# A change to a kernel

A Trainium2 kernel in raw Bass. Each change is traced through the code before it is run; then its result is given, and at the end why.

## The inputs

From the reference program:

~~~python
kernel_name = 'mk_metaformer_d1_conv_nchw384_r4_fc019b'
~~~

The reference program's inputs, by name, type and shape:

~~~text
x: float32 [1, 96, 48, 48]
L0_conv_w_qkv: float32 [288, 96]
L0_conv_b_qkv: float32 [288]
L0_conv_w_dw: float32 [288, 1, 3, 3]
L0_conv_b_dw: float32 [288]
L0_conv_w_proj: float32 [96, 96]
L0_conv_b_proj: float32 [96]
L0_conv_temperature: float32 [8, 1, 1]
L0_conv_a1: float32 [1]
L0_conv_a2: float32 [1]
L0_conv_a3: float32 [1]
L0_conv_a4: float32 [1]
L0_ffn_gate_w: float32 [96, 4]
L0_ffn_gate_b: float32 [4]
L0_ffn_w1: float32 [4, 96, 384]
L0_ffn_b1: float32 [4, 384]
L0_ffn_w2: float32 [4, 384, 96]
L0_ffn_b2: float32 [4, 96]
~~~

## The kernel

This version passes the check below. Parts that the changes do not touch are left out, as marked.

~~~python
import concourse.bass as bass
from concourse import mybir
from contextlib import ExitStack
F32 = mybir.dt.float32
F32R = mybir.dt.float32r
BF16 = mybir.dt.bfloat16
I32 = mybir.dt.int32
ALU = mybir.AluOpType
ACT = mybir.ActivationFunctionType
AX = mybir.AxisListType
C = 96
C1 = C + 1
IMG = 48
TOK = IMG * IMG
POOL = IMG // 2
PIX = POOL * POOL
PAD = POOL + 2
HEADS = 8
DH = C // HEADS
KEEP = (DH // 2, DH * 2 // 3, DH * 3 // 4, DH * 4 // 5)
CUTS = tuple(sorted(set(KEEP)))
NK = len(CUTS)
E = 4
HID = 4 * C
HT = HID // 128
NH = E * HT
BR = 5
BPX = BR * POOL
BLOCKS = (BPX,) * 4 + (PIX - 4 * BPX,)
NB = len(BLOCKS)
PH = 4
CH = PH * BPX
NT = NB * PH
NPAIR = NH // 2
LAG = 2
HB = 3
BANK = 512
HP = PIX // 2
TB = PIX // C
COLS = NB * CH
XW = C + E
P_QKV = 0
P_PROJ = P_QKV + 3 * C
P_PG = P_PROJ + C
P_PN = P_PG + E
P_GATE = P_PN + C1
P_DW = P_GATE + E
P_BDW = P_DW + 27
P_TEMP = P_BDW + 3
P_A = P_TEMP + 1
P_B2 = P_A + 4
P_END = P_B2 + E
K_ID = 0
K_BLK = K_ID + 128
K_THR = K_BLK + C
K_CEN = K_THR + DH * DH
K_GTHR = K_CEN + C
K_BG = K_GTHR + E * E
K_END = K_BG + E
S_RSQ = 0
S_NEG = S_RSQ + NT
S_EPS1 = S_NEG + NT
S_EPS2 = S_EPS1 + NT
S_GUARD = S_EPS2 + NT
S_END = S_GUARD + 2
LN1_GROUPS = (0, PH, 2 * PH, NT)
XT_PIECES = (0, 4, 8, 14, NT)
Q, K, V = 0, 1, 2
QKV_ORDER = ((Q, 0), (K, 0), (V, 0), (Q, 1), (K, 1), (V, 1), (Q, 2), (Q, 3), (K, 2), (Q, 4), (K, 3), (K, 4),
             (V, 2), (V, 3), (V, 4))
QKV_BANKS = (0, 1, 2, 6, 7)
QK_TURNS = {Q: (1, 2), K: (0, 5)}
XG_CUTS = (0, 3, 6, 8, 12, 17, NT)
V_EARLY = 6
V_ROWS = (0, BR, POOL // 2)
WHOLE = (0, 1, 2, 3)
KEPT = 4
R_MAGIC = 1596536000.0
R_C0 = 1.6056
R_K = 0.375 ** 0.5
IDLE_START = 16
def projected(g, c):
    return QKV_ORDER.index((g, c)) + 1
def owner(k):
    return ((0, 1, 2, 0) if k < 3 * PH else (1, 1, 2, 2))[k % PH]
def owner2(k):
    return ((0, 1, 2, 0) if k < 2 * PH else (1, 2, 1, 2) if k < 3 * PH else (0, 1, 2, 2))[k % PH]
def owned(k, who, of):
    return sum(of(i) == who for i in range(k + 1))
def splits(n):
    return sum(i not in WHOLE for i in range(n + 1))
def finished(q):
    return tuple(e for e in range(E) if (HT * e + HT - 1) // 2 == q)
def build(nc, x, xt, par, b1, w1, w2, const, scratch, out):
    ctx = ExitStack()
    with ctx:
        def sb(name, shape, dt=F32):
            return ctx.enter_context(nc.sbuf_tensor(name, shape, dt))
        def sem(name):
            return ctx.enter_context(nc.semaphore(name))
        psum = ctx.enter_context(nc.psum_tensor("psum", [128, 8 * BANK], F32))
        def bank(b, rows=C, cols=BANK, at=0):
            return psum[0:rows, b * BANK + at:b * BANK + at + cols]
        xs = sb("xs", [C, COLS])
        pars = sb("pars", [C1, P_END])
        cst = sb("cst", [128, K_END])
        ident = cst[:, K_ID:K_ID + 128]
        steps = sb("steps", [128, S_END])
        idle_b = sb("idle_b", [128, BANK], BF16)
        w1s = sb("w1s", [C1, E * HID])
        w1_hi = sb("w1_hi", [C1, E * HID], F32R)
        w1_lo = sb("w1_lo", [C1, E * HID], F32R)
        w2s = sb("w2s", [128, NH * C])
        w2_hi = sb("w2_hi", [128, NH * C], F32R)
        w2_lo = sb("w2_lo", [128, NH * C], F32R)
        xte = sb("xte", [BPX, NT * C])
        x2t = sb("x2t", [BPX, NT * C])
        xnt = sb("xnt", [BPX, NT * C])
        g1 = sb("g1", [C, E])
        stats = sb("stats", [BPX, NT * 6])
        mv = sb("mv", [BPX, NT * 2])
        rs = {n: sb("rs_" + n, [BPX, NT]) for n in ("v", "nv", "s", "t", "u", "y", "z", "w", "r", "nmr")}
        xn = sb("xn", [C1, COLS])
        xn_hi = sb("xn_hi", [C1, COLS], F32R)
        xn_lo = sb("xn_lo", [C1, COLS], F32R)
        pooled = sb("pooled", [C, 3 * PAD * PAD])
        diag = sb("diag", [C, 18 * C])
        qkc = sb("qkc", [C, 2 * PIX])
        qkt = sb("qkt", [C, 2 * PIX])
        vc = sb("vc", [C, PIX])
        rqt = sb("rqt", [C, 1])
        warm = sb("warm", [C, 1])
        sqj = sb("sqj", [C, PIX])
        ssq = sb("ssq", [C, 3])
        rn = {n: sb("rn_" + n, [C, 2]) for n in ("v", "nv", "s", "t", "u", "y", "z", "w", "r")}
        aw = sb("aw", [C, NK])
        rblk = sb("rblk", [C, C])
        sc_blk = sb("sc_blk", [C, C])
        sc = sb("sc", [C, DH])
        nmax = sb("nmax", [C, 1])
        ex = sb("ex", [C, DH])
        dif = sb("dif", [C, DH * DH])
        rank = sb("rank", [C, DH])
        kept = sb("kept", [C, NK * DH])
        ksum = sb("ksum", [C, NK])
        coef = sb("coef", [C, NK])
        scaled = sb("scaled", [C, NK * DH])
        att = sb("att", [C, DH])
        att_blk = sb("att_blk", [C, C])
        att_t = sb("att_t", [C, C])
        go = sb("go", [C1, NB * BPX])
        pr = sb("pr", [C, PIX])
        gs = sb("gs", [BPX, NT * E])
        gm = sb("gm", [BPX, NT])
        gth = sb("gth", [BPX, NT * E])
        gnum = sb("gnum", [BPX, NT * E])
        gden = sb("gden", [BPX, NT * E])
        gex = sb("gex", [BPX, NT * E])
        gdif = sb("gdif", [BPX, NT * E * E])
        grank = sb("grank", [BPX, NT * E])
        gsum = sb("gsum", [BPX, 2 * NT])
        gate = sb("gate", [BPX, NT * E])
        gate_t = sb("gate_t", [NT * E, BPX])
        gb = sb("gb", [C, (NB - 1) * E * CH])
        hf = sb("hf", [128, HB * 2 * CH])
        h_hi = sb("h_hi", [128, HB * 2 * CH], F32R)
        h_lo = sb("h_lo", [128, HB * 2 * CH], F32R)
        y0 = pooled
        xt_in = [sem(f"xt_in{i}") for i in range(len(XT_PIECES) - 1)]
        x_in, par_in, ident_in, cst_in, w1_in, w2_in = (
            sem(n) for n in ("x_in", "par_in", "ident_in", "cst_in", "w1_in", "w2_in"))
        dve_chain = sem("dve_chain")
        idle_set, border_set, xn_left, xn_right, go_one, hl_rows = (
            sem(n) for n in ("idle_set", "border_set", "xn_left", "xn_right", "go_one", "hl_rows"))
        g1_done, g1_copied, g2_done, g2_copied = (sem(n) for n in ("g1_done", "g1_copied", "g2_done", "g2_copied"))
        diag_set = sem("diag_set")
        w_hi, w_lo = sem("w_hi"), sem("w_lo")
        ln1_stats, ln1_rstd = sem("ln1_stats"), sem("ln1_rstd")
        normed = [sem(f"normed_{n}") for n in ("dve", "act", "pool")]
        turned, xn_ready = sem("turned"), sem("xn_ready")
        qkv_done, pool_done = sem("qkv_done"), sem("pool_done")
        vconv_done, v_half = sem("vconv_done"), sem("v_half")
        kconv_done, k_ready, q_first, q_tap, v_first, v_tap = (
            sem(n) for n in ("kconv_done", "k_ready", "q_first", "q_tap", "v_first", "v_tap"))
        aw_copied, aw_set = sem("aw_copied"), sem("aw_set")
        q_squared, k_squared, rk_done, spread_done = (
            sem(n) for n in ("q_squared", "k_squared", "rk_done", "spread_done"))
        qkt_done, qkt_copied, score_done = sem("qkt_done"), sem("qkt_copied"), sem("score_done")
        nmax_done, exp_done, att_ready, att_turned, att_copied = (
            sem(n) for n in ("nmax_done", "exp_done", "att_ready", "att_turned", "att_copied"))
        xg_done = sem("xg_done")
        av_done, go_done, proj_done, proj_copied = (
            sem(n) for n in ("av_done", "go_done", "proj_done", "proj_copied"))
        x2p_done, x2t_added, ln2_stats, ln2_rstd = (
            sem(n) for n in ("x2p_done", "x2t_added", "ln2_stats", "ln2_rstd"))
        normed2 = [sem(f"normed2_{n}") for n in ("dve", "act", "pool")]
        turned2, xn2_hi, xn2_lo = sem("turned2"), sem("xn2_hi"), sem("xn2_lo")
        gs_read = sem("gs_read")
        gs_done, tanh_done, gate_done, gate_turned, gate_copied, gate_out = (
            sem(n) for n in ("gs_done", "tanh_done", "gate_done", "gate_turned", "gate_copied", "gate_out"))
        gb_in = [sem(f"gb_in{c}") for c in range(NB)]
        l1_done, gelu_done, h_split, l2_done = (sem(n) for n in ("l1_done", "gelu_done", "h_split", "l2_done"))
        last_l1, last_gelu, last_split = sem("last_l1"), sem("last_gelu"), sem("last_split")
        y0_done, kept_gated, y_gated = sem("y0_done"), sem("kept_gated"), sem("y_gated")
        acc = [sem(f"acc{c}") for c in range(NB)]
        out_done = sem("out_done")
        block = ctx.enter_context(nc.Block())
        def padded(g):
            return pooled[:, g * PAD * PAD:(g + 1) * PAD * PAD].rearrange("p (a b) -> p a b", b=PAD)
        def tap(g, t, b):
            dy, dx = divmod(t, 3)
            r = b * POOL // 2 + dy
            return padded(g)[:, r:r + POOL // 2, dx:dx + POOL]
        def tap_all(g, t):
            dy, dx = divmod(t, 3)
            return padded(g)[:, dy:dy + POOL, dx:dx + POOL]
        def grid(ap):
            return ap.rearrange("p (a b) -> p a b", b=POOL)
        def half(ap, b, base=0):
            return ap[:, base + b * HP:base + (b + 1) * HP]
        def cols(ap, c, n=CH):
            return ap[:, c * n:(c + 1) * n]
        def phases(ap, c):
            return ap.rearrange("p (y n) -> p y n", y=PH)[:, :, 0:BLOCKS[c]]
        def block_of(ap, c):
            return phases(cols(ap, c), c)
        def out_of(b, c, rows=C):
            return phases(bank(b, rows, CH), c)
        def two_banks(b, c):
            return psum[:, b * BANK:(b + 2) * BANK].rearrange("p (j n) -> p j n", n=BANK)[:, :, 0:CH].rearrange(
                "p j (y n) -> p j y n", y=PH)[:, :, :, 0:BLOCKS[c]]
        def pair_of(ap, n):
            return cols(ap, n % HB, 2 * CH).rearrange("p (j y n) -> p j y n", j=2, y=PH)[:, :, :, 0:BLOCKS[n // NPAIR]]
        def by_tile(t, e=E):
            return t[:, :].rearrange("p (t e) -> p t e", e=e)
        def per_expert(t):
            return t.unsqueeze(2).broadcast_to([BPX, NT, E])
        def turn_bank(c):
            return (3, 5)[c % 2]
        def turn_bank2(c):
            return 6 + (c - 1) % 2 if c else 5
        def spread_gates(c):
            return cols(gb, c, E * CH) if c < NB - 1 else xn[0:C, 0:E * CH]
        def slot(g):
            return cols(qkt if g < KEPT else qkc, g % 2)
        def gates_of(c, e):
            return spread_gates(c).rearrange("p (y e n) -> p y e n", y=PH, e=E)[:, :, e, 0:BLOCKS[c]]
        @block.sync
        def _(sp):
            for i, (a, b) in enumerate(zip(XT_PIECES, XT_PIECES[1:])):
                sp.dma_start(xte[:, a * C:b * C], xt[:, a * C:b * C]).then_inc(xt_in[i], 16)
            sp.wait_ge(xt_in[1], 16)
            sp.dma_start(xs[:, :], x).then_inc(x_in, 16)
            sp.dma_start(w1s[0:C, :].rearrange("p (e h) -> p e h", e=E),
                         w1.rearrange("e d h -> d e h")).then_inc(w1_in, 16)
            sp.dma_start(w1s[C:C1, :], b1).then_inc(w1_in, 16)
            sp.dma_start(w2s[:, :].rearrange("p (j d) -> p j d", d=C),
                         w2.rearrange("e (t p) d -> p (e t) d", p=128)).then_inc(w2_in, 16)
            sp.wait_ge(gate_copied, 1)
            sp.dma_start(scratch, gate_t[:, :]).then_inc(gate_out, 16)
            sp.wait_ge(gate_out, 16)
            for c in range(NB):
                rows = scratch[c * PH * E:(c + 1) * PH * E, :].rearrange("a b -> (a b)")
                sp.dma_start(spread_gates(c), rows.unsqueeze(0).broadcast_to([C, E * CH])).then_inc(gb_in[c], 16)
            for c in range(NB):
                sp.wait_ge(acc[c], E + 1)
                sp.dma_start(out[:, c * CH:(c + 1) * CH], cols(xs, c)).then_inc(out_done, 16)
            sp.wait_ge(out_done, 16 * NB)
        @block.gpsimd
        def _(pool):
            def diagonal(i, g, t):
                w = P_DW + 9 * g + t
                pool.tensor_scalar(diag[:, i * C:(i + 1) * C], ident[0:C, 0:C], pars[0:C, w:w + 1], None,
                                   ALU.mult).then_inc(diag_set, 1)
            def normalise(k, src, done):
                pool.tensor_scalar(xnt[:, k * C:(k + 1) * C], src[:, k * C:(k + 1) * C], rs["r"][:, k:k + 1],
                                   rs["nmr"][:, k:k + 1], ALU.mult, ALU.add).then_inc(done[2], 1)
            def w1_low(i):
                s = slice(i * HID, (i + 1) * HID)
                pool.wait_ge(w_hi, i + 1)
                pool.tensor_tensor(w1_lo[:, s], w1s[:, s], w1_hi[:, s].bitcast(F32), ALU.subtract).then_inc(w_lo, 1)
            pool.memset(xn[C:C1, 0:COLS // 2], 1.0).then_inc(xn_left, 1)
            pool.memset(pooled[:, :], 0.0).then_inc(border_set, 1)
            pool.wait_ge(xn_left, 1)
            pool.memset(go[:, :], 1.0).then_inc(go_one, 1)
            pool.wait_ge(ln1_rstd, 1)
            normalise(2, xte, normed)
            pool.wait_ge(ident_in, 16)
            pool.wait_ge(par_in, 32)
            for t in range(3):
                diagonal(t, K, t)
            pool.wait_ge(ln1_rstd, 2)
            normalise(6, xte, normed)
            for t in range(3, 9):
                diagonal(t, K, t)
            pool.wait_ge(ln1_rstd, 3)
            for k in range(2 * PH, NT):
                if owner(k) == 2:
                    normalise(k, xte, normed)
            for i in range(E):
                w1_low(i)
            for t in range(9):
                diagonal(9 + t, V, t)
            pool.tensor_copy(aw[:, :], pars[0:C, P_A:P_A + NK]).then_inc(aw_copied, 1)
            for i, kk in enumerate(KEEP[NK:]):
                j = CUTS.index(kk)
                pool.wait_ge(aw_copied, i + 1)
                pool.tensor_tensor(aw[:, j:j + 1], aw[:, j:j + 1], pars[0:C, P_A + NK + i:P_A + NK + i + 1],
                                   ALU.add).then_inc(aw_set, 1)
            pool.wait_ge(att_ready, 1)
            pool.wait_ge(w_hi, E + 1)
            for i in range(E):
                s = slice(i * HT * C, (i + 1) * HT * C)
                pool.tensor_tensor(w2_lo[:, s], w2s[:, s], w2_hi[:, s].bitcast(F32), ALU.subtract).then_inc(w_lo, 1)
            pool.wait_ge(ln2_rstd, 1)
            normalise(2, x2t, normed2)
            pool.wait_ge(ln2_rstd, 2)
            for k in range(PH, NT):
                if owner2(k) == 2:
                    normalise(k, x2t, normed2)
        @block.scalar
        def _(act):
            act.dma_start(cst[:, 0:K_BLK], const[:, 0:K_BLK]).then_inc(ident_in, 16)
            act.dma_start(pars[0:C, :], par[0:C, :]).then_inc(par_in, 16)
            act.dma_start(pars[C:C1, :], par[C:C1, :]).then_inc(par_in, 16)
            act.dma_start(cst[:, K_BLK:K_END], const[:, K_BLK:K_END]).then_inc(cst_in, 16)
            def normalise(k, src, done):
                act.activation(xnt[:, k * C:(k + 1) * C], src[:, k * C:(k + 1) * C], ACT.Identity,
                               scale=rs["r"][:, k:k + 1], bias=rs["nmr"][:, k:k + 1]).then_inc(done[1], 1)
            def take(c):
                act.wait_ge(turned, c + 1)
                act.activation(block_of(xn, c)[0:C], out_of(turn_bank(c), c), ACT.Copy).then_inc(xn_ready, 1)
            def w1_high(i):
                s = slice(i * HID, (i + 1) * HID)
                act.activation(w1_hi[:, s], w1s[:, s], ACT.Copy).then_inc(w_hi, 1)
            act.wait_ge(ln1_rstd, 1)
            normalise(1, xte, normed)
            take(0)
            act.wait_ge(ln1_rstd, 2)
            normalise(5, xte, normed)
            take(1)
            act.wait_ge(g1_done, 1)
            act.activation(g1[:, :], bank(4, cols=E, at=NT * E), ACT.Copy).then_inc(g1_copied, 1)
            act.wait_ge(g2_done, 1)
            act.activation(pars[0:C1, P_PG:P_PG + E], bank(5, rows=C1, cols=E), ACT.Copy).then_inc(g2_copied, 1)
            act.wait_ge(ln1_rstd, 3)
            normalise(9, xte, normed)
            normalise(12, xte, normed)
            normalise(13, xte, normed)
            take(2)
            normalise(16, xte, normed)
            normalise(17, xte, normed)
            take(3)
            take(4)
            act.wait_ge(w1_in, 32)
            for i in range(E):
                w1_high(i)
            def conv_bias(g):
                return pars[0:C, P_BDW + g:P_BDW + g + 1]
            def tap_weight(g, t):
                return pars[0:C, P_DW + 9 * g + t:P_DW + 9 * g + t + 1]
            def k_evict(b):
                act.wait_ge(kconv_done, b + 1)
                act.activation(half(qkc, b, PIX), bank((3, 5)[b], cols=HP), ACT.Identity,
                               bias=conv_bias(K)).then_inc(k_ready, 1)
            def turn_copy(g, b, at):
                act.wait_ge(qkt_done, at)
                act.activation(half(qkt, b, g * PIX), bank(QK_TURNS[g][b], cols=HP), ACT.Copy).then_inc(qkt_copied, 1)
            def k_square(b):
                act.wait_ge(k_ready, b + 1)
                act.activation(half(sqj, b), half(qkc, b, PIX), ACT.Square, accum_out=ssq[:, 1 + b:2 + b]).then_inc(
                    k_squared, 1)
            act.wait_ge(pool_done, projected(Q, NB - 1))
            act.activation(grid(qkc[:, 0:PIX]), tap_all(Q, 0), ACT.Identity, scale=tap_weight(Q, 0),
                           bias=conv_bias(Q)).then_inc(q_first, 1)
            act.wait_ge(xn_left, 1)
            act.wait_ge(xn_right, 1)
            act.activation(xn_hi[C:C1, :], xn[C:C1, :], ACT.Copy).then_inc(hl_rows, 1)
            act.activation(xn_lo[C:C1, :], xn[C:C1, :], ACT.Copy, scale=0.0).then_inc(hl_rows, 1)
            act.wait_ge(w2_in, 16)
            act.activation(w2_hi[:, :], w2s[:, :], ACT.Copy).then_inc(w_hi, 1)
            k_evict(0)
            k_square(0)
            act.wait_ge(pool_done, projected(V, NB - 1))
            act.activation(grid(half(vc, 1)), tap(V, 0, 1), ACT.Identity, scale=tap_weight(V, 0),
                           bias=conv_bias(V)).then_inc(v_first, 1)
            act.wait_ge(q_tap, 8)
            act.wait_ge(k_squared, 1)
            act.activation(sqj[:, :], qkc[:, 0:PIX], ACT.Square, accum_out=ssq[:, 0:1]).then_inc(q_squared, 1)
            turn_copy(K, 0, 1)
            turn_copy(Q, 0, 2)
            turn_copy(Q, 1, 3)
            act.wait_ge(q_squared, 1)
            act.wait_ge(kconv_done, 2)
            act.activation(half(sqj, 1), bank(5, cols=HP), ACT.Square, bias=conv_bias(K),
                           accum_out=ssq[:, 2:3]).then_inc(k_squared, 1)
            k_evict(1)
            turn_copy(K, 1, 4)
            act.wait_ge(nmax_done, 1)
            act.activation(ex[:, :], sc[:, :], ACT.Exp, bias=nmax[:, 0:1]).then_inc(exp_done, 1)
            act.activation(warm[:, :], ssq[:, 0:1], ACT.Gelu)
            act.wait_ge(go_one, 1)
            def attended(b, i, j):
                act.wait_ge(av_done, b + 1)
                act.activation(go[0:C, i:j], bank((0, 2, 1)[b], cols=j - i), ACT.Gelu).then_inc(go_done, 1)
            def v_evict(i):
                act.wait_ge(vconv_done, i + 1)
                at, to = V_ROWS[i] * POOL, V_ROWS[i + 1] * POOL
                act.activation(vc[:, at:to], bank((7, 6)[i], cols=to - at), ACT.Identity, bias=conv_bias(V)).then_inc(
                    v_half, 1)
            v_evict(0)
            v_evict(1)
            attended(0, 0, BPX)
            attended(1, BPX, HP)
            attended(2, HP, PIX)
            def p_copy(b):
                act.wait_ge(proj_done, b + 1)
                act.activation(half(pr, b), bank((3, 6)[b], cols=HP), ACT.Copy).then_inc(proj_copied, 1)
            def take2(c):
                act.wait_ge(turned2, c + 1)
                act.activation(block_of(xn_hi, c)[0:C], out_of(turn_bank2(c), c), ACT.Copy).then_inc(xn2_hi, 1)
            def gelu(n):
                act.wait_ge(l1_done, n + 1)
                if n >= HB:
                    act.wait_ge(l2_done, 2 * (n - HB + 1))
                src = two_banks(n % 2 * 2, n // NPAIR)
                if n not in WHOLE:
                    act.activation(pair_of(h_hi, n), src, ACT.Gelu)
                act.activation(pair_of(hf, n), src, ACT.Gelu).then_inc(gelu_done, 1)
            def last_gelus(n):
                act.wait_ge(l2_done, 2 * (n - HB + 1))
                for j in range(2):
                    act.wait_ge(last_l1, j + 1)
                    src = two_banks(n % 2 * 2, n // NPAIR)[:, j]
                    act.activation(pair_of(h_hi, n)[:, j], src, ACT.Gelu)
                    act.activation(pair_of(hf, n)[:, j], src, ACT.Gelu).then_inc(last_gelu, 1)
            def keep(e):
                act.wait_ge(l2_done, HT * (e + 1))
                act.activation(cols(y0, e), bank(4 + e % 2, cols=CH), ACT.Identity,
                               bias=pars[0:C, P_B2 + e:P_B2 + e + 1]).then_inc(y0_done, 1)
            act.wait_ge(ln2_rstd, 1)
            normalise(1, x2t, normed2)
            take2(0)
            p_copy(0)
            p_copy(1)
            gelu(0)
            gelu(1)
            gelu(2)
            act.wait_ge(ln2_rstd, 2)
            for k in range(PH, NT):
                if owner2(k) == 1:
                    normalise(k, x2t, normed2)
            gelu(3)
            keep(0)
            act.wait_ge(gs_done, 1)
            act.activation(gth[:, :], gs[:, :], ACT.Tanh, scale=0.5).then_inc(tanh_done, 1)
            gelu(4)
            keep(1)
            take2(1)
            gelu(5)
            act.wait_ge(gate_turned, 1)
            act.activation(gate_t[:, :], bank(7, NT * E, BPX), ACT.Copy).then_inc(gate_copied, 1)
            gelu(6)
            keep(2)
            take2(2)
# ... lines 466 to 477 left out
        def _(dve):
            marks = [0]
            def mark(ins):
                marks[0] += 1
                ins.then_inc(dve_chain, 1)
                return marks[0]
            def need(n):
                dve.wait_ge(dve_chain, n)
# ... lines 486 to 522 left out
            def moments(z, which):
                return mv[:, :].rearrange("p (t k) -> p t k", k=2)[:, z, which]
            def less_mean(z, done):
                dve.scalar_tensor_tensor(rs["nmr"][:, z], moments(z, 0), -1.0, rs["r"][:, z], ALU.mult,
                                         ALU.mult).then_inc(done, 1)
            def stats1(k):
                if k in XT_PIECES:
                    dve.wait_ge(xt_in[XT_PIECES.index(k)], 16)
                dve.bn_stats(stats[:, k * 6:(k + 1) * 6], xte[:, k * C:(k + 1) * C]).then_inc(ln1_stats, 1)
            def moments1(k):
                dve.wait_ge(ln1_stats, k + 1)
                return mark(dve.bn_aggr(mv[:, 2 * k:2 * k + 2], stats[:, k * 6:(k + 1) * 6]))
            def normalise(k, src, done):
                dve.tensor_scalar(xnt[:, k * C:(k + 1) * C], src[:, k * C:(k + 1) * C], mv[:, 2 * k:2 * k + 1],
                                  rs["r"][:, k:k + 1], ALU.subtract, ALU.mult).then_inc(done[0], 1)
# ... lines 538 to 542 left out
            def group(i):
                return range(LN1_GROUPS[i], LN1_GROUPS[i + 1])
            def root1(i):
                for k in group(i):
                    n = moments1(k)
                need(n)
                z = slice(LN1_GROUPS[i], LN1_GROUPS[i + 1])
                return rsqrt(rs, z, BPX, moments(z, 1), S_EPS1, ALU.add), z
            def pool_block(n):
                g, c = QKV_ORDER[n]
                dve.wait_ge(qkv_done, n + 1)
                rows = BLOCKS[c] // POOL
                dve.tensor_reduce(padded(g)[:, 1 + BR * c:1 + BR * c + rows, 1:1 + POOL],
                                  out_of(QKV_BANKS[n % 5], c).rearrange("p y (a b) -> p a b y", b=POOL),
                                  AX.X, ALU.max).then_inc(pool_done, 1)
# ... lines 558 to 599 left out
            def v_add_tap(t):
                w = pars[0:C, P_DW + 9 * V + t:P_DW + 9 * V + t + 1]
                if t == 1:
                    dve.wait_ge(v_first, 1)
                    dve.wait_ge(pool_done, projected(V, NB - 1))
                else:
                    dve.wait_ge(v_tap, t - 1)
                o = grid(half(vc, 1))
                dve.scalar_tensor_tensor(o, tap(V, t, 1), w, o, ALU.mult, ALU.add).then_inc(v_tap, 1)
# ... lines 609 to 650 left out
            def add_x(c):
                dve.wait_ge(x2p_done, 1 if c == 0 else 2)
                p = bank(7, BPX, C, at=c * XW).unsqueeze(1).broadcast_to([BPX, PH, C])
                dve.tensor_tensor(cols(x2t, c, PH * C).rearrange("p (y n) -> p y n", y=PH), p,
                                  cols(xte, c, PH * C).rearrange("p (y n) -> p y n", y=PH),
                                  ALU.add).then_inc(x2t_added, 1)
            def stats2(k):
                dve.wait_ge(x2t_added, k // PH + 1)
                dve.bn_stats(stats[:, k * 6:(k + 1) * 6], x2t[:, k * C:(k + 1) * C]).then_inc(ln2_stats, 1)
            def moments2(k):
                dve.wait_ge(ln2_stats, k + 1)
                return mark(dve.bn_aggr(mv[:, 2 * k:2 * k + 2], stats[:, k * 6:(k + 1) * 6]))
            def low2(c):
                dve.wait_ge(xn2_hi, c + 1)
                dve.tensor_tensor(block_of(xn_lo, c)[0:C], out_of(turn_bank2(c), c),
                                  block_of(xn_hi, c)[0:C].bitcast(F32), ALU.subtract).then_inc(xn2_lo, 1)
# ... lines 667 to 733 left out
            def add_residual(c):
                p = pr[:, c * BPX:c * BPX + BLOCKS[c]].unsqueeze(1).broadcast_to([C, PH, BLOCKS[c]])
                dve.tensor_tensor(block_of(xs, c), block_of(xs, c), p, ALU.add).then_inc(acc[c], 1)
            def split(n):
                if n in WHOLE:
                    return
                dve.wait_ge(gelu_done, n + 1)
                dve.tensor_tensor(pair_of(h_lo, n), pair_of(hf, n), pair_of(h_hi, n).bitcast(F32),
                                  ALU.subtract).then_inc(h_split, 1)
            def last_splits(n):
                for j in range(2):
                    dve.wait_ge(last_gelu, j + 1)
                    dve.tensor_tensor(pair_of(h_lo, n)[:, j], pair_of(hf, n)[:, j],
                                      pair_of(h_hi, n)[:, j].bitcast(F32), ALU.subtract).then_inc(last_split, 1)
            def weigh(c, e):
                dve.wait_ge(gb_in[c], 16)
                g = c * E + e
                if g < KEPT:
                    dve.wait_ge(y0_done, g + 1)
                    dve.tensor_tensor(phases(slot(g), c), phases(cols(y0, g), c), gates_of(c, e),
                                      ALU.mult).then_inc(kept_gated, 1)
                else:
                    dve.wait_ge(l2_done, c * NH + (e + 1) * HT)
                    dve.scalar_tensor_tensor(phases(slot(g), c), out_of(4 + e % 2, c), pars[0:C, P_B2 + e:P_B2 + e + 1],
                                             gates_of(c, e), ALU.add, ALU.mult).then_inc(y_gated, 1)
            def add_expert(c, e):
                g = c * E + e
                if g < KEPT:
                    dve.wait_ge(kept_gated, g + 1)
                else:
                    dve.wait_ge(y_gated, g - KEPT + 1)
                dve.wait_ge(acc[c], e + 1)
                dve.tensor_tensor(block_of(xs, c), block_of(xs, c), phases(slot(g), c), ALU.add).then_inc(acc[c], 1)
            low2(1)
            split(4)
            split(5)
            dve.wait_ge(x_in, 16)
            dve.wait_ge(xg_done, 1)
            dve.wait_ge(proj_copied, 2)
            for c in range(2):
                add_residual(c)
            last = NB * NPAIR - 1
            for n in range(NPAIR, last + 1):
                c, p = divmod(n, NPAIR)
                if n == last:
                    last_splits(n)
                else:
                    split(n)
                if n == 6:
                    low2(2)
                    add_residual(2)
                if n == 7:
                    add_residual(3)
                    add_residual(4)
                if n == 9:
                    low2(3)
                if n == 11:
                    low2(4)
                d, q = divmod(n - LAG, NPAIR)
                for e in finished(q) if d else ():
                    weigh(d, e)
                if 9 <= n <= 12:
                    weigh(0, n - 9)
                for e in finished(q) if d else ():
                    add_expert(d, e)
                if 9 <= n <= 12:
                    add_expert(0, n - 9)
            for q in range(NPAIR - LAG, NPAIR):
                for e in finished(q):
                    weigh(NB - 1, e)
                    add_expert(NB - 1, e)
        @block.tensor
        def _(pe):
            def idle(n, b):
                for _ in range(n):
                    pe.matmul(bank(b, 128), idle_b[:, 0:128], idle_b[:, :], start=True, stop=True)
            def three(o, w_h, w_l, m_h, m_l, start=True, stop=True, low=None):
                pe.matmul(o, w_h, m_h, start=start, stop=False)
                pe.matmul(o, w_l, m_h, start=False, stop=False)
                if low:
                    pe.wait_ge(*low)
                return pe.matmul(o, w_h, m_l, start=False, stop=stop)
            def turn(c):
                if c >= 2:
                    pe.wait_ge(xn_ready, c - 1)
                n = BLOCKS[c]
                for y in range(PH):
                    k = c * PH + y
                    pe.wait_ge(normed[owner(k)], owned(k, owner(k), owner))
                    ins = pe.transpose(bank(turn_bank(c), cols=n, at=y * BPX), xnt[0:n, k * C:(k + 1) * C],
                                       ident[0:n, 0:n])
                ins.then_inc(turned, 1)
            def x_scores(i):
                for k in range(XG_CUTS[i], XG_CUTS[i + 1]):
                    ins = pe.matmul(bank(4, BPX, E, at=k * E), xs[:, k * BPX:(k + 1) * BPX], g1[:, :], start=True,
                                    stop=True)
                return ins
            def k_convolve(b, a, z):
                if a == 0 and b == 0:
                    pe.wait_ge(xn_ready, NB)
                    pe.wait_ge(pool_done, projected(K, 2))
                elif a == 0:
                    pe.wait_ge(pool_done, projected(K, NB - 1))
                for t in range(a, z):
                    pe.wait_ge(diag_set, t + 1)
                    ins = pe.matmul(bank((3, 5)[b], cols=HP), diag[:, t * C:(t + 1) * C], tap(K, t, b),
                                    start=(t == 0), stop=(t == 8))
                if z == 9:
                    ins.then_inc(kconv_done, 1)
            def v_convolve(i, a, z):
                at, to = V_ROWS[i], V_ROWS[i + 1]
                if a == 0:
                    pe.wait_ge(pool_done, projected(V, NB - 1))
                for t in range(a, z):
                    dy, dx = divmod(t, 3)
                    pe.wait_ge(diag_set, 9 + t + 1)
                    ins = pe.matmul(bank((7, 6)[i], cols=(to - at) * POOL), diag[:, (9 + t) * C:(10 + t) * C],
                                    padded(V)[:, at + dy:to + dy, dx:dx + POOL], start=(t == 0), stop=(t == 8))
                if z == 9:
                    ins.then_inc(vconv_done, 1)
            def project_qkv(n):
                g, c = QKV_ORDER[n]
                pe.wait_ge(xn_ready, c + 1)
                if n >= 5:
                    pe.wait_ge(pool_done, n - 4)
                pe.matmul(out_of(QKV_BANKS[n % 5], c), pars[0:C1, P_QKV + g * C:P_QKV + (g + 1) * C], block_of(xn, c),
                          start=True, stop=True).then_inc(qkv_done, 1)
            pe.wait_ge(idle_set, 1)
            idle(IDLE_START, 3)
            pe.wait_ge(ident_in, 16)
            turn(0)
            idle(2, 0)
            pe.wait_ge(par_in, 32)
            pe.wait_ge(xn_left, 1)
            pe.wait_ge(xn_right, 1)
            for n in range(3):
                project_qkv(n)
            turn(1)
            pe.wait_ge(cst_in, 16)
            pe.matmul(bank(4, cols=E, at=NT * E), cst[0:C, K_CEN:K_CEN + C], pars[0:C, P_GATE:P_GATE + E], start=True,
                      stop=True).then_inc(g1_done, 1)
            for n in range(3, 6):
                project_qkv(n)
            pe.wait_ge(g1_copied, 1)
            pe.matmul(bank(5, rows=C1, cols=E), pars[0:C, P_PN:P_PN + C1], g1[:, :], start=True,
                      stop=True).then_inc(g2_done, 1)
            idle(2, 3)
            turn(2)
            pe.wait_ge(x_in, 16)
            x_scores(0)
            pe.wait_ge(g2_copied, 1)
            turn(3)
            project_qkv(6)
            turn(4)
            for n in range(7, 15):
                project_qkv(n)
            k_convolve(0, 0, 9)
            k_convolve(1, 0, 6)
            def turn_pixels(g, b):
                for t in range(TB // 2):
                    at = g * PIX + b * HP + t * C
                    ins = pe.transpose(bank(QK_TURNS[g][b], cols=C, at=t * C), qkc[:, at:at + C], ident[0:C, 0:C])
                ins.then_inc(qkt_done, 1)
            def scores(j):
                return pe.matmul(bank(3, cols=C), qkt[:, j * C:(j + 1) * C], qkt[:, PIX + j * C:PIX + (j + 1) * C],
                                 start=(j == 0), stop=(j == TB - 1))
            pe.wait_ge(k_ready, 1)
            turn_pixels(K, 0)
            pe.wait_ge(q_tap, 8)
            pe.wait_ge(pool_done, projected(V, 2))
            turn_pixels(Q, 0)
            turn_pixels(Q, 1)
            k_convolve(1, 6, 9)
            pe.wait_ge(qkt_copied, 2)
            for j in range(TB // 2):
                scores(j)
            v_convolve(0, 0, 3)
            pe.wait_ge(k_ready, 2)
            turn_pixels(K, 1)
            x_scores(1)
            pe.wait_ge(qkt_copied, 4)
            for j in range(TB // 2, TB):
                ins = scores(j)
            ins.then_inc(score_done, 1)
            pe.wait_ge(rk_done, 1)
            pe.matmul(bank(4, cols=C, at=2 * C), rn["r"][:, 1:2].broadcast_to([C, C]), ident[0:C, 0:C], start=True,
                      stop=True).then_inc(spread_done, 1)
            v_convolve(0, 3, 9)
            v_convolve(1, 0, 9)
            pe.wait_ge(att_ready, 1)
            pe.transpose(bank(3, cols=C, at=128), att_blk[:, :], ident[0:C, 0:C]).then_inc(att_turned, 1)
            x_scores(2)
            pe.wait_ge(v_half, 1)
            pe.wait_ge(att_copied, 1)
            pe.matmul(bank(0, cols=BPX), att_t[:, :], vc[:, 0:BPX], start=True, stop=True).then_inc(av_done, 1)
            pe.wait_ge(v_half, 2)
            pe.matmul(bank(2, cols=HP - BPX), att_t[:, :], vc[:, BPX:HP], start=True, stop=True).then_inc(av_done, 1)
            x_scores(3)
            def project(c):
                return pe.matmul(bank(7, BPX, XW, at=c * XW), go[:, c * BPX:(c + 1) * BPX], pars[:, P_PROJ:P_PROJ + XW],
                                 start=True, stop=True)
            def turn2(c):
                if c == 1:
                    pe.wait_ge(proj_copied, 2)
                if c == 2:
                    pe.wait_ge(gate_copied, 1)
                if c >= 3:
                    pe.wait_ge(xn2_lo, c - 1)
                n = BLOCKS[c]
                for y in range(PH):
                    k = c * PH + y
                    pe.wait_ge(normed2[owner2(k)], owned(k, owner2(k), owner2))
                    ins = pe.transpose(bank(turn_bank2(c), cols=n, at=y * BPX), xnt[0:n, k * C:(k + 1) * C],
                                       ident[0:n, 0:n])
                ins.then_inc(turned2, 1)
            pe.wait_ge(go_done, 1)
            project(0).then_inc(x2p_done, 1)
            pe.wait_ge(v_tap, 8)
            pe.matmul(bank(1, cols=HP), att_t[:, :], half(vc, 1), start=True, stop=True).then_inc(av_done, 1)
            x_scores(4)
            pe.wait_ge(go_done, 3)
            pe.wait_ge(att_copied, 1)
            pe.wait_ge(spread_done, 1)
            for b in range(2):
                pe.matmul(bank((3, 6)[b], cols=HP), pars[:, P_PROJ:P_PROJ + C], half(go, b), start=True,
                          stop=True).then_inc(proj_done, 1)
            pe.wait_ge(x2t_added, 1)
            for c in range(1, NB):
                ins = project(c)
            ins.then_inc(x2p_done, 1)
            turn2(0)
            x_scores(5).then_inc(xg_done, 1)
            def first(n):
                c, p = divmod(n, NPAIR)
                if n == 1:
                    pe.wait_ge(proj_copied, 1)
                if n >= 2:
                    pe.wait_ge(gelu_done, n - 1)
                if p == 0:
                    pe.wait_ge(xn2_hi, c + 1)
                for j in (2 * p, 2 * p + 1):
                    w = slice(j * 128, (j + 1) * 128)
                    ins = three(out_of(2 * (n % 2) + j % 2, c, 128), w1_hi[:, w], w1_lo[:, w], block_of(xn_hi, c),
                                block_of(xn_lo, c), low=(xn2_lo, c + 1) if j == 0 else None)
                    if n == NB * NPAIR - 1:
                        ins.then_inc(last_l1, 1)
                if n < NB * NPAIR - 1:
                    ins.then_inc(l1_done, 1)
            def output_free(g):
                if g == 0:
                    pe.wait_ge(gs_read, 1)
                if g < 2:
                    return
                if g - 2 < KEPT:
                    pe.wait_ge(y0_done, g - 1)
                else:
                    pe.wait_ge(y_gated, g - 2 - KEPT + 1)
            def second(n):
                c, p = divmod(n, NPAIR)
                if n in WHOLE:
                    pe.wait_ge(gelu_done, n + 1)
                elif n < NB * NPAIR - 1:
                    pe.wait_ge(w_lo, 2 * E)
                    pe.wait_ge(h_split, splits(n))
                for j in (2 * p, 2 * p + 1):
                    e, t = divmod(j, HT)
                    if n == NB * NPAIR - 1:
                        pe.wait_ge(last_split, j - 2 * p + 1)
                    if t == 0:
                        output_free(c * E + e)
                    o = out_of(4 + e % 2, c)
                    w = slice(j * C, (j + 1) * C)
                    if n in WHOLE:
                        ins = pe.matmul(o, w2s[:, w], pair_of(hf, n)[:, j % 2], start=(t == 0), stop=(t == HT - 1))
                    else:
                        ins = three(o, w2_hi[:, w], w2_lo[:, w], pair_of(h_hi, n)[:, j % 2], pair_of(h_lo, n)[:, j % 2],
                                    start=(t == 0), stop=(t == HT - 1))
                    ins.then_inc(l2_done, 1)
            pe.wait_ge(w_lo, E)
            pe.wait_ge(w2_in, 16)
            pe.wait_ge(hl_rows, 2)
            for n in range(NB * NPAIR):
                first(n)
                if n >= LAG:
                    second(n - LAG)
                if n == 4:
                    turn2(1)
                if n == 5:
                    pe.wait_ge(gate_done, 1)
                    pe.transpose(bank(7, NT * E, BPX), gate[:, :], ident[0:BPX, 0:BPX]).then_inc(gate_turned, 1)
                if n == 6:
                    turn2(2)
                if n == 9:
                    turn2(3)
                if n == 11:
                    turn2(4)
            for n in range(NB * NPAIR - LAG, NB * NPAIR):
                second(n)
def _constants(gate_b):
    import numpy as np
    k = np.zeros((128, K_END), np.float32)
    k[:, K_ID:K_ID + 128] = np.eye(128)
    k[:C, K_BLK:K_BLK + C] = np.kron(np.eye(HEADS), np.ones((DH, DH)))
    k[:, K_THR:K_THR + DH * DH] = np.tril(np.full((DH, DH), -1e-37), -1).reshape(-1)
    k[:C, K_CEN:K_CEN + C] = np.eye(C) - 1.0 / C
    k[:, K_GTHR:K_GTHR + E * E] = np.tril(np.full((E, E), -1e-37), -1).reshape(-1)
    k[:, K_BG:K_BG + E] = gate_b
    return k
def kernel(x, L0_conv_w_qkv, L0_conv_b_qkv, L0_conv_w_dw, L0_conv_b_dw, L0_conv_w_proj, L0_conv_b_proj,
           L0_conv_temperature, L0_conv_a1, L0_conv_a2, L0_conv_a3, L0_conv_a4,
           L0_ffn_gate_w, L0_ffn_gate_b, L0_ffn_w1, L0_ffn_b1, L0_ffn_w2, L0_ffn_b2):
    import numpy as np
    import concourse.bacc as bacc
    from concourse import mybir as mb
    from concourse.bass_utils import run_bass_kernel_spmd as run
    f = lambda a: np.ascontiguousarray(np.asarray(a))
    par = np.zeros((C1, P_END), np.float32)
    par[:C, P_QKV:P_QKV + 3 * C] = f(L0_conv_w_qkv).T
    par[C, P_QKV:P_QKV + 3 * C] = f(L0_conv_b_qkv)
    par[:C, P_PROJ:P_PROJ + C] = f(L0_conv_w_proj).T
    par[C, P_PROJ:P_PROJ + C] = f(L0_conv_b_proj)
    par[:C, P_PN:P_PN + C] = f(L0_conv_w_proj)
    par[:C, P_PN + C] = f(L0_conv_b_proj)
    par[:C, P_GATE:P_GATE + E] = f(L0_ffn_gate_w)
    par[:C, P_DW:P_DW + 27] = f(L0_conv_w_dw).reshape(3, C, 9).transpose(1, 0, 2).reshape(C, 27)
    par[:C, P_BDW:P_BDW + 3] = f(L0_conv_b_dw).reshape(3, C).T
    par[:C, P_TEMP] = np.repeat(f(L0_conv_temperature).reshape(-1), DH)
    for i, a in enumerate((L0_conv_a1, L0_conv_a2, L0_conv_a3, L0_conv_a4)):
        par[:C, P_A + i] = f(a)[0]
    par[:C, P_B2:P_B2 + E] = f(L0_ffn_b2).T
    xp = np.zeros((C, PH, NB * BPX), np.float32)
    xp[:, :, :PIX] = f(x).reshape(C, POOL, 2, POOL, 2).transpose(0, 2, 4, 1, 3).reshape(C, PH, PIX)
    xp = f(xp.reshape(C, PH, NB, BPX).transpose(0, 2, 1, 3))
    xt = f(xp.transpose(3, 1, 2, 0))
    arrays = {
        "x": xp.reshape(C, COLS),
        "xt": xt.reshape(BPX, NT * C),
        "par": par,
        "b1": f(L0_ffn_b1).reshape(1, E * HID),
        "w1": f(L0_ffn_w1),
        "w2": f(L0_ffn_w2),
        "consts": _constants(f(L0_ffn_gate_b)),
    }
    nc = bacc.Bacc("TRN2", target_bir_lowering=False, num_devices=1)
    args = [nc.dram_tensor(n, a.shape, mb.dt.float32, kind="ExternalInput").ap() for n, a in arrays.items()]
    scratch = nc.dram_tensor("gates", (NT * E, BPX), mb.dt.float32, kind="Internal").ap()
    out = nc.dram_tensor("out", (C, COLS), mb.dt.float32, kind="ExternalOutput").ap()
    build(nc, *args, scratch, out)
    r = run(nc, [arrays], core_ids=[0])
    y = r.results[0]["out"].reshape(C, NB, PH, BPX).transpose(0, 2, 1, 3).reshape(C, PH, NB * BPX)[:, :, :PIX]
    y = y.reshape(C, 2, 2, POOL, POOL).transpose(0, 3, 1, 4, 2)
    return f(y).reshape(1, C, IMG, IMG)
~~~

## The check

Each version is built for the chip and then run in the instruction-level simulator with its race detector on. The run must end, and the outputs must be finite and agree with the reference within bounds. A version can fail by a data race, a semaphore race, a deadlock, NaN or inf, wrong values, a read of memory that it has not written, or a refusal by the build. The simulator fills memory that was never written with NaN and refuses most reads of bytes that still belong to an earlier tile.

## Change 1, to the kernel above

~~~diff
--- before.py
+++ after.py
@@ -70,7 +70,7 @@
              (V, 2), (V, 3), (V, 4))
 QKV_BANKS = (0, 1, 2, 6, 7)
 QK_TURNS = {Q: (1, 2), K: (0, 5)}
-XG_CUTS = (0, 3, 6, 8, 12, 17, NT)
+XG_CUTS = (0, 3, 6, 8, 12, 16, NT)
 V_EARLY = 6
 V_ROWS = (0, BR, POOL // 2)
 WHOLE = (0, 1, 2, 3)
@@ -262,6 +262,8 @@
             for c in range(NB):
                 rows = scratch[c * PH * E:(c + 1) * PH * E, :].rearrange("a b -> (a b)")
                 sp.dma_start(spread_gates(c), rows.unsqueeze(0).broadcast_to([C, E * CH])).then_inc(gb_in[c], 16)
+                if c == 0:
+                    sp.wait_ge(gb_in[0], 16)
             for c in range(NB):
                 sp.wait_ge(acc[c], E + 1)
                 sp.dma_start(out[:, c * CH:(c + 1) * CH], cols(xs, c)).then_inc(out_done, 16)
@@ -951,6 +953,7 @@
             pe.wait_ge(v_tap, 8)
             pe.matmul(bank(1, cols=HP), att_t[:, :], half(vc, 1), start=True, stop=True).then_inc(av_done, 1)
             x_scores(4)
+            idle(2, 5)
             pe.wait_ge(go_done, 3)
             pe.wait_ge(att_copied, 1)
             pe.wait_ge(spread_done, 1)
~~~

### Trace

1. The hunks in order.
 - `XG_CUTS` changes 17 to 16: `x_scores(4)` and `x_scores(5)`, bank 4, `xs`, `g1`, `xg_done`.
 - The sync queue gains `sp.wait_ge(gb_in[0], 16)` after the c = 0 gate DMA: `gb_in[0]`, and the issue time of the four later gate DMAs.
 - The PE queue gains `idle(2, 5)` after `x_scores(4)`: two matmuls over all of bank 5, reading `idle_b`.

2. Cuts. NT = NB*PH = 5*4 = 20. Piece 0 is k 0..2, piece 1 is 3..5, piece 2 is 6..7, piece 3 is 8..11, piece 4 is now 12..15 and piece 5 is 16..19. Every k is still computed once, and no piece is empty, so `ins` exists for `x_scores(5).then_inc(xg_done, 1)`. Only k = 16 moves. It writes bank 4 columns 64..67 and reads `xs` columns 16*115..17*115.

3. Could k = 16 now read `xs` after it has been overwritten? The in-place writes come from `add_residual` and `add_expert`, and DVE executes `dve.wait_ge(xg_done, 1)` before the first. The increment rides on k = 19. The Trainium skill (TensorE page) says matmuls start and complete in program order, so k = 16 is finished then. The load side is `pe.wait_ge(x_in, 16)` before `x_scores(0)`.

4. Could k = 16 meet another engine in bank 4? Its new place is after `turn2(0)`, beside k = 17..19, which write the same bank there already. The printed bank 4 readers are `g1` (long past) and `keep`/`weigh`, behind `l2_done`. The write that starts `l2_done` comes after `pe.wait_ge(gs_read, 1)`. The gate score read and the spread read lie in left-out lines. The spread matmul is followed on PE by `att_ready`, before pieces 2 to 5. These scores do not accumulate: each has `start=True, stop=True`, so the cleared bits of the bank harm no open group. No group is open in bank 4 there, as `second(0)` comes later.

5. Sync wait. Does 16 arrive? The c = 0 DMA was just issued and adds 16, with no other printed increment of `gb_in[0]`. It needs only `gate_out`, already reached. DVE also waits for 16 in `weigh(0, e)`; two waiters on a value that never falls do not disturb each other. The later four DMAs go out later: c = 1..3 into `gb`, c = 4 into `xn[0:C, 0:1840]`. A delay takes them further from the old readers of `xn`. Their consumers, `weigh(c, e)`, wait on their own `gb_in[c]`. Nothing that the c = 0 load needs depends on a later gate load, so no cycle forms. The `out` stores come later still and wait on `acc[c]`.

6. Idle matmuls: operands. `bank(5, 128)` is 128 partitions by 512 fp32, precisely one 2 KiB bank. `idle_b[:, 0:128]` is a 128-column stationary operand, and `idle_b[:, :]` has 512 moving columns, both bf16. `pe.wait_ge(idle_set, 1)` precedes the first idle group on this queue; the fill itself is in left-out lines. No printed line writes `idle_b` again.

7. Who still needs bank 5 at that point? In time order, with the g2 product between `turn(1)` and `turn(3)`:
 - `turn(1)` and `turn(3)`, read by `take(1)` and `take(3)`; `k_convolve(0, ...)` later waits `xn_ready` at NB = 5.
 - The g2 product, read before `g2_copied`.
 - `k_convolve(1, ...)`, read by the Square with `ssq[:, 2:3]` and then `k_evict(1)`. PE waits `k_ready` at 2, and ScalarE is strict FIFO, so the Square has gone by too.
 - `turn_pixels(K, 1)`, read by `turn_copy(K, 1, 4)`.

 The copy order on ScalarE is K0, Q0, Q1, K1, so `qkt_copied` 4 is exactly the copy of bank 5. PE runs `pe.wait_ge(qkt_copied, 4)` before the second half of the scores, far ahead of the idle pair.

8. Would the idle pair destroy live data? After K1 the next printed bank 5 write is `turn2(0)`, since `turn_bank2(0)` is 5. It stands after the idle pair on PE, and its transposes replace the columns read by `take2(0)` and `low2(0)`. Those reads wait for `turned2` and `xn2_hi`. Attention products are in banks 0, 2 and 1, projections in 3, 6 and 7, the value convolution in 7 and 6. No open accumulation lives in bank 5. First-layer outputs use 0..3; expert output in 5 starts with its own `start=True` much later.

9. Could the pair stall the queue? It waits for nothing; `av_done` at 3 was attached to an earlier matmul, so ScalarE's third `attended` and `go_done` 3 proceed.

10. `rsqrt` and several DVE lines are left out; no printed line gives them bank 5 in this window. The riskiest new access is the idle write to all of bank 5, and `pe.wait_ge(qkt_copied, 4)` closes it against the last reader. The other two edits keep their waits satisfied. The forecast is a pass.

Verdict before the run: it passes the check (chance of passing: 94 in 100).

### Result

The version passed the check. It also gave the right result on a Trainium2 chip.

## Why change 1 passed

A near version failed with a data race:

~~~text
PsumBankConflict: PSUM bank conflict (core 0): PE WRITE(psum) and the earlier Activation READ(psum) both use PSUM bank 2, partitions 0-31, and nothing orders them: the earlier instruction is Activation instruction #42 and engine PE is only synchronized with Activation instructions through #41.
Prior Instruction I-219 : ACT Activation wait:S[av_done]>=2 out=[dt.float32@go_set+120:[[600, 96], [1, 168]]] in=[dt.float32@psum_set+1024:[[4096, 96], [1, 168]], 0, 1, 0] func=ActivationFunctionType.Gelu  update:S[go_done]++1
[cut]
~~~

From that version to this one:

~~~diff
--- before.py
+++ after.py
@@ -263,4 +263,6 @@
                 rows = scratch[c * PH * E:(c + 1) * PH * E, :].rearrange("a b -> (a b)")
                 sp.dma_start(spread_gates(c), rows.unsqueeze(0).broadcast_to([C, E * CH])).then_inc(gb_in[c], 16)
+                if c == 0:
+                    sp.wait_ge(gb_in[0], 16)
             for c in range(NB):
                 sp.wait_ge(acc[c], E + 1)
@@ -952,5 +954,5 @@
             pe.matmul(bank(1, cols=HP), att_t[:, :], half(vc, 1), start=True, stop=True).then_inc(av_done, 1)
             x_scores(4)
-            idle(2, 2)
+            idle(2, 5)
             pe.wait_ge(go_done, 3)
             pe.wait_ge(att_copied, 1)
~~~

The weakest place is `idle(2, 5)`. It stands after `pe.wait_ge(go_done, 1)` but before `pe.wait_ge(go_done, 3)`, and each of its matmuls writes a whole bank.

In bank 5 the last earlier reader is `turn_copy(K, 1, 4)`. PE has passed `pe.wait_ge(qkt_copied, 4)` before the second half of the scores, so that read is complete. The next user, `turn2(0)`, follows on PE and writes its own columns before `take2(0)` may read them.

The near version had `idle(2, 2)` at the same spot. Bank 2 holds the second attention product, which `attended(1, BPX, HP)` reads with a Gelu. The message shows that reader: it waits `av_done` at 2, starts at element 1024 = 2*512 and spans 168 = 288 - 120 columns. PE was synchronized with ScalarE only through #41, and this read is #42. The wait for `go_done` 3 comes one line too late to cover it.

The rule is in the message and on the PSUM page: two engines in one bank and quadrant must be ordered.

The moved score k = 16 stays ahead of `xg_done`, and the added sync wait is met by the 16 of the DMA just issued.

The trace in hindsight. The forecast was right. Step 7 decided it, by finding the last bank 5 reader and the wait on `qkt_copied` at 4; step 8 covered the next writer.

Step 2 is false in "`xs` columns 16*115..17*115": BPX is 5*24 = 120, so the columns are 1920 up to 2040. Step 5 is false in "`xn[0:C, 0:1840]`": E*CH is 4*480 = 1920. Neither slip touches an ordering.

Steps 4, 6 and 10 leaned on left-out lines, for the gate score and spread reads, the fill of `idle_b`, and possible DVE use of bank 5. The pass in the simulator and the right chip result raise no objection there.

To carry over. When a filler matmul is added or moved to another PSUM bank, find the last reader of that bank on another engine and check that PE has already waited for that read at the filler's position, not on the next line.
